# Layer 1 mixing: the first product of the second partial sum moves to the Scalar engine, with recounted semaphores and a reordered Vector step

A Trainium2 kernel in raw Bass, reviewed for correctness before it was run.

## The reference

~~~python
import numpy as np
import jax
import jax.numpy as jnp
def _softmax(x, axis=-1):
    return jax.nn.softmax(x, axis=axis)
def _gelu(x):
    return jax.nn.gelu(x, approximate=True)
def _silu(x):
    return jax.nn.silu(x)
def _sigmoid(x):
    return jax.nn.sigmoid(x)
def _layernorm(x, axis=-1, eps=1e-05):
    m = jnp.mean(x, axis=axis, keepdims=True)
    v = jnp.var(x, axis=axis, keepdims=True)
    return (x - m) / jnp.sqrt(v + eps)
def _scatter_add(tgt, idx, src, axis=0):
    return tgt.at[idx].add(src)
def _segment_sum(src, seg, n):
    return jax.ops.segment_sum(src, seg, n)
kernel_name = 'mk_cond_resid_d4_seqx_r4_b1aca9'
def setup_inputs(seed: int=0):
    np.random.seed(seed)
    _w = jnp.asarray
    def _rec_inputs():
        import jax
        import jax.numpy as jnp
        _rk = jax.random.key(seed)
        x = 7.22e-05 + 1 * jax.random.normal(jax.random.fold_in(_rk, 1), (64, 64, 256), jnp.float32)
        _lenS = 64 - jax.random.randint(jax.random.fold_in(_rk, 7), (64,), 0, max(1, 64 // 4) + 1, jnp.int32)
        _lenS2 = 64 - jax.random.randint(jax.random.fold_in(_rk, 8), (64,), 0, max(1, 64 // 4) + 1, jnp.int32)
        cond_8 = -0.104238 + 1.01173 * jax.random.normal(jax.random.fold_in(_rk, 11), (64, 8), jnp.float32)
        return (x, cond_8)
    x, cond_8 = _rec_inputs()
    def _L0_cond_setup():
        import jax, jax.numpy as jnp
        import numpy as np
        TOP_K = 2
        NUM_MOE_LAYERS = 12
        def _gemma_mlp(x, gate_w, up_w, down_w):
            g = jnp.einsum('bsh,hi->bsi', x, gate_w)
            u = jnp.einsum('bsh,hi->bsi', x, up_w)
            return jnp.einsum('bsi,ih->bsh', jax.nn.gelu(g, approximate=True) * u, down_w)
        key = jax.random.key(seed)
        ks = jax.random.split(key, 8)
        B, S, H, I, E = (32, 64, 256, 1024, 8)
        std = 0.02
        return {'x': jax.random.normal(ks[0], (B, S, H), jnp.float32), 'router_logits': jax.random.normal(ks[1], (B, E), jnp.float32), 'skill_gate': jax.random.normal(ks[2], (E, H, I), jnp.float32) * std, 'skill_up': jax.random.normal(ks[3], (E, H, I), jnp.float32) * std, 'skill_down': jax.random.normal(ks[4], (E, I, H), jnp.float32) * std, 'shared_gate': jax.random.normal(ks[5], (H, I), jnp.float32) * std, 'shared_up': jax.random.normal(ks[6], (H, I), jnp.float32) * std, 'shared_down': jax.random.normal(ks[7], (I, H), jnp.float32) * std}
    _L0_cond_all = _L0_cond_setup()
    _L0_cond_in = {k: v for k, v in _L0_cond_all.items() if k in ('skill_gate', 'skill_up', 'skill_down', 'shared_gate', 'shared_up', 'shared_down')}
    del _L0_cond_all
    def _L1_cond_setup():
        import jax, jax.numpy as jnp
        import numpy as np
        key = jax.random.key(seed)
        k1, k2, k3, k4, k5 = jax.random.split(key, 5)
        B, N, T, O, G = (32, 64, 256, 256, 8)
        x = jax.random.normal(k1, (B, N, T), dtype=jnp.float32)
        y = jax.random.uniform(k2, (B, G), dtype=jnp.float32)
        weight = jax.random.normal(k3, (G, O, T), dtype=jnp.float32) * (1.0 / np.sqrt(T))
        mask = jax.random.uniform(k4, (O, T), dtype=jnp.float32)
        bias = jax.random.normal(k5, (O,), dtype=jnp.float32)
        return {'x': x, 'y': y, 'weight': weight, 'mask': mask, 'bias': bias}
    _L1_cond_all = _L1_cond_setup()
    _L1_cond_in = {k: v for k, v in _L1_cond_all.items() if k in ('weight', 'mask', 'bias')}
    del _L1_cond_all
    def _L2_cond_setup():
        import jax, jax.numpy as jnp
        import numpy as np
        R = 16
        ALPHA = 32.0
        SCALING = ALPHA / R
        key = jax.random.key(seed)
        ks = jax.random.split(key, 6)
        B, T, C, O, E = (16, 375, 256, 256, 8)
        x = jax.random.normal(ks[0], (B, T, C), dtype=jnp.float32)
        w = jax.random.uniform(ks[1], (B, E), dtype=jnp.float32)
        W_base = jax.random.normal(ks[2], (O, C), dtype=jnp.float32) * 0.02
        b_base = jax.random.normal(ks[3], (O,), dtype=jnp.float32) * 0.02
        As = jax.random.normal(ks[4], (E, R, C), dtype=jnp.float32) * 0.02
        Bs = jax.random.normal(ks[5], (E, O, R), dtype=jnp.float32) * 0.02
        return {'x': x, 'w': w, 'W_base': W_base, 'b_base': b_base, 'As': As, 'Bs': Bs}
    _L2_cond_all = _L2_cond_setup()
    _L2_cond_in = {k: v for k, v in _L2_cond_all.items() if k in ('W_base', 'b_base', 'As', 'Bs')}
    del _L2_cond_all
    def _L3_cond_setup():
        import jax, jax.numpy as jnp
        import numpy as np
        B, S, D = (16, 512, 256)
        E, H = (8, 512)
        key = jax.random.key(seed)
        ks = jax.random.split(key, 8)
        scale = 0.02
        x = jax.random.normal(ks[0], (B, S, D), dtype=jnp.float32)
        opcode_onehot = jax.random.uniform(ks[1], (B, E), dtype=jnp.float32)
        W_up = jax.random.normal(ks[2], (E, H, D), dtype=jnp.float32) * scale
        b_up = jnp.zeros((E, H), dtype=jnp.float32)
        W_gate = jax.random.normal(ks[3], (E, H, D), dtype=jnp.float32) * scale
        b_gate = jnp.zeros((E, H), dtype=jnp.float32)
        W_down = jax.random.normal(ks[4], (E, D, H), dtype=jnp.float32) * scale
        b_down = jnp.zeros((E, D), dtype=jnp.float32)
        return {'x': x, 'opcode_onehot': opcode_onehot, 'W_up': W_up, 'b_up': b_up, 'W_gate': W_gate, 'b_gate': b_gate, 'W_down': W_down, 'b_down': b_down}
    _L3_cond_all = _L3_cond_setup()
    _L3_cond_in = {k: v for k, v in _L3_cond_all.items() if k in ('W_up', 'b_up', 'W_gate', 'b_gate', 'W_down', 'b_down')}
    del _L3_cond_all
    return {'x': x, 'cond_8': cond_8, 'L0_cond_skill_gate': _L0_cond_in['skill_gate'], 'L0_cond_skill_up': _L0_cond_in['skill_up'], 'L0_cond_skill_down': _L0_cond_in['skill_down'], 'L0_cond_shared_gate': _L0_cond_in['shared_gate'], 'L0_cond_shared_up': _L0_cond_in['shared_up'], 'L0_cond_shared_down': _L0_cond_in['shared_down'], 'L1_cond_weight': _L1_cond_in['weight'], 'L1_cond_mask': _L1_cond_in['mask'], 'L1_cond_bias': _L1_cond_in['bias'], 'L2_cond_W_base': _L2_cond_in['W_base'], 'L2_cond_b_base': _L2_cond_in['b_base'], 'L2_cond_As': _L2_cond_in['As'], 'L2_cond_Bs': _L2_cond_in['Bs'], 'L3_cond_W_up': _L3_cond_in['W_up'], 'L3_cond_b_up': _L3_cond_in['b_up'], 'L3_cond_W_gate': _L3_cond_in['W_gate'], 'L3_cond_b_gate': _L3_cond_in['b_gate'], 'L3_cond_W_down': _L3_cond_in['W_down'], 'L3_cond_b_down': _L3_cond_in['b_down']}
def reference(x, cond_8, L0_cond_skill_gate, L0_cond_skill_up, L0_cond_skill_down, L0_cond_shared_gate, L0_cond_shared_up, L0_cond_shared_down, L1_cond_weight, L1_cond_mask, L1_cond_bias, L2_cond_W_base, L2_cond_b_base, L2_cond_As, L2_cond_Bs, L3_cond_W_up, L3_cond_b_up, L3_cond_W_gate, L3_cond_b_gate, L3_cond_W_down, L3_cond_b_down):
    import jax
    import jax.numpy as jnp
    def _L0_cond_ref(x, router_logits, skill_gate, skill_up, skill_down, shared_gate, shared_up, shared_down):
        import jax, jax.numpy as jnp
        import numpy as np
        TOP_K = 2
        NUM_MOE_LAYERS = 12
        def _gemma_mlp(x, gate_w, up_w, down_w):
            g = jnp.einsum('bsh,hi->bsi', x, gate_w)
            u = jnp.einsum('bsh,hi->bsi', x, up_w)
            return jnp.einsum('bsi,ih->bsh', jax.nn.gelu(g, approximate=True) * u, down_w)
        B = x.shape[0]
        E = skill_gate.shape[0]
        rw = jax.nn.softmax(router_logits.astype(jnp.float32), axis=-1)
        w, sel = jax.lax.top_k(rw, TOP_K)
        w = w / w.sum(axis=-1, keepdims=True)
        w = w.astype(x.dtype)
        scale = 1.0 / NUM_MOE_LAYERS
        w = scale * w + (1.0 - scale) * jax.lax.stop_gradient(w)
        dense_w = jnp.zeros((B, E), x.dtype).at[jnp.arange(B)[:, None], sel].add(w)
        def step(acc, params):
            g, u, d, we = params
            return (acc + we[:, None, None] * _gemma_mlp(x, g, u, d), None)
        out, _ = jax.lax.scan(step, jnp.zeros_like(x), (skill_gate, skill_up, skill_down, dense_w.T))
        out = out + _gemma_mlp(x, shared_gate, shared_up, shared_down)
        return out
    def _L1_cond_ref(x, y, weight, mask, bias):
        import jax, jax.numpy as jnp
        import numpy as np
        masked_w = weight * mask[None, :, :]
        w_bot = jnp.einsum('bg,got->bot', y, masked_w)
        return jnp.einsum('bnt,bot->bno', x, w_bot) + bias
    def _L2_cond_ref(x, w, W_base, b_base, As, Bs):
        import jax, jax.numpy as jnp
        import numpy as np
        R = 16
        ALPHA = 32.0
        SCALING = ALPHA / R
        out = jnp.einsum('btc,oc->bto', x, W_base) + b_base
        h = jnp.einsum('btc,erc->bter', x, As)
        lora = jnp.einsum('bter,eor,be->bto', h, Bs, w)
        return out + lora * SCALING
    def _L3_cond_ref(x, opcode_onehot, W_up, b_up, W_gate, b_gate, W_down, b_down):
        import jax, jax.numpy as jnp
        import numpy as np
        B, S, D = (16, 512, 256)
        E, H = (8, 512)
        expert = jnp.argmax(opcode_onehot, axis=-1)
        wu, bu = (W_up[expert], b_up[expert])
        wg, bg = (W_gate[expert], b_gate[expert])
        wd, bd = (W_down[expert], b_down[expert])
        up = jnp.einsum('bsd,bhd->bsh', x, wu) + bu[:, None, :]
        gate = jnp.einsum('bsd,bhd->bsh', x, wg) + bg[:, None, :]
        hidden = jax.nn.silu(up) * gate
        out = jnp.einsum('bsh,bdh->bsd', hidden, wd) + bd[:, None, :]
        return out
    x = x + _L0_cond_ref(x, cond_8, L0_cond_skill_gate, L0_cond_skill_up, L0_cond_skill_down, L0_cond_shared_gate, L0_cond_shared_up, L0_cond_shared_down)
    x = x + _L1_cond_ref(x, cond_8, L1_cond_weight, L1_cond_mask, L1_cond_bias)
    x = x + _L2_cond_ref(x, cond_8, L2_cond_W_base, L2_cond_b_base, L2_cond_As, L2_cond_Bs)
    x = x + _L3_cond_ref(x, cond_8, L3_cond_W_up, L3_cond_b_up, L3_cond_W_gate, L3_cond_b_gate, L3_cond_W_down, L3_cond_b_down)
    return x
_drawn_inputs = setup_inputs
def setup_inputs(seed=0):
    import zlib
    import numpy as np
    out = dict(_drawn_inputs(seed))
    spreads = {'L3_cond_b_up': (0.0, 0.8), 'L3_cond_b_gate': (0.0, 0.8), 'L3_cond_b_down': (0.0, 0.1)}
    factors = {'L2_cond_b_base': 7.118}
    for name, (base, spread) in spreads.items():
        noise = np.random.default_rng([zlib.crc32(name.encode()), seed]).standard_normal(out[name].shape)
        drawn = base * np.exp(spread * noise) if base else spread * noise
        out[name] = jnp.asarray(drawn.astype(out[name].dtype))
    for name, factor in factors.items():
        out[name] = (out[name] * factor).astype(out[name].dtype)
    return out
~~~

## The kernel before

This version passed the check below.

Parts that the change does not touch are left out, as marked.

~~~python
from contextlib import ExitStack
import concourse.bass as bass
from concourse import mybir
F32 = mybir.dt.float32
F32R = mybir.dt.float32r
I32 = mybir.dt.int32
ALU = mybir.AluOpType
ACT = mybir.ActivationFunctionType
AX = mybir.AxisListType
P = 128
NB, S, D = 64, 64, 256
E = 8
DC = D // P
I0, I3 = 1024, 512
R, ALPHA = 16, 32.0
NSH = NB // 2
NR0 = (2 * NB + E) // 2
FIRST = 4
TURNLESS = 2 * (NSH - FIRST)
G0 = NSH + NR0
G3 = (NB + E) // 2
SLOTS0, SLOTS3 = 2 * NR0, 2 * G3
SLOTS = SLOTS0 + SLOTS3
PIECE = 1024
NRAW = 3
# ... lines 26 to 30 left out
NBIAS = 2 * I3 + D
BIASAT = NSH + EXP0 // D
NONE = NB
TOP_SCALE = 1.0 / 12
WARM_UP = 12
DMA_RING = 6144
STEP12 = 12 * E
STEP3 = STEP12 + 10
def build(nc, x, xT, cond, w0, w1, mask, b1, w2, b2, w3, b3, out):
    with ExitStack() as ctx:
        def sb(name, shape, dt=F32):
            return ctx.enter_context(nc.sbuf_tensor(name, shape, dt))
        def sem(name):
            return ctx.enter_context(nc.semaphore(name))
# ... lines 45 to 48 left out
        RS = sb("RS", [P, 4096], F32R)
        FS = sb("FS", [P, 2560])
# ... lines 51 to 55 left out
        weight0 = sb("weight0", [P, NR0])
        Y1 = sb("Y1", [P, NSH, E])
        is3 = sb("is3", [64, G3])
        place = sb("place", [1, SLOTS], I32)
# ... lines 60 to 67 left out
        XSET = [RS[:, at:at + 1024] for at in (0, 3072)]
# ... lines 69 to 80 left out
        x1 = [FS[:, 256:512], FS[:, 512:768]]
        x2 = [FS[:, 768:1024], FS[:, 1024:1280]]
        mixed = FS[:, 1280:1536]
        ranks = FS[:, 1536:1664]
        gathered = [FS[:, 0:256], FS[:, 256:512]]
# ... lines 86 to 103 left out
        bank = [ctx.enter_context(nc.psum_tensor(f"bank{k}", [P, 512], F32)) for k in range(8)]
        gate_ps, up_ps, turn_ps, out_ps = bank[0:2], bank[2:4], bank[4:6], bank[6:8]
        l1_ps, turnx_ps, turn1_ps, l2_ps, turnr_ps = bank[0:4], bank[4], bank[5], bank[6], bank[7]
        up3_ps, gate3_ps, turn3_ps, turnh_ps, out3_ps = bank[0], bank[1], bank[2], bank[3], bank[7]
        first_in = [sem(f"first_in{i}") for i in range(6)]
        first_hi, first_ready = sem("first_hi"), sem("first_ready")
        x_in_acc = sem("x_in_acc")
        cond_in, cond_wide_in = sem("cond_in"), sem("cond_wide_in")
        consts_made, bias_room, bias_in = sem("consts_made"), sem("bias_room"), sem("bias_in")
        zeros_made = sem("zeros_made")
        route_step = sem("route_step")
        route_max, route_exp, route_masks = sem("route_max"), sem("route_exp"), sem("route_masks")
        route_counts, route_slots, route_sums = sem("route_counts"), sem("route_slots"), sem("route_sums")
        route_read = sem("route_read")
        tables_ready = sem("tables_ready")
        raw_in = [sem(f"raw_in{k}") for k in range(NRAW)]
        raw_free = sem("raw_free")
        mask_in, masked = sem("mask_in"), sem("masked")
        split_step = sem("split_step")
        rows_step = sem("rows_step")
        biases_in = sem("biases_in")
        xraw_in = [sem(f"xraw_in{p}") for p in range(2)]
        xh_done, xl_done = sem("xh_done"), sem("xl_done")
        gate_done, up_done = sem("gate_done"), sem("up_done")
        gelu_done, hid_done, turn_done = sem("gelu_done"), sem("hid_done"), sem("turn_done")
        hh_done, hl_done = sem("hh_done"), sem("hl_done")
        down_done, acc_done = sem("down_done"), sem("acc_done")
        cross_done, x1_done, t1_done = sem("cross_done"), sem("x1_done"), sem("t1_done")
        x1h_done, x1l_done = sem("x1h_done"), sem("x1l_done")
        l1_done, mix_step, mix_last = sem("l1_done"), sem("mix_step"), sem("mix_last")
        mix_done = sem("mix_done")
        t2_done, x2h_done, x2l_done = sem("t2_done"), sem("x2h_done"), sem("x2l_done")
        base_done, ranks_done, turnr_done = sem("base_done"), sem("ranks_done"), sem("turnr_done")
        rh_done, rl_done, lora_done = sem("rh_done"), sem("rl_done"), sem("lora_done")
        kept_done = sem("kept_done")
        x3_done, spread_done = sem("x3_done"), sem("spread_done")
        gathered_done, t3_done = sem("gathered_done"), sem("t3_done")
        x3h_done, x3l_done, pick_done = sem("x3h_done"), sem("x3l_done"), sem("pick_done")
        up3_done, gate3_done = sem("up3_done"), sem("gate3_done")
        silu_done, hid3_done, turnh_done = sem("silu_done"), sem("hid3_done"), sem("turnh_done")
        h3h_done, h3l_done = sem("h3h_done"), sem("h3l_done")
        down3_done = sem("down3_done")
        y_done = sem("y_done")
        out_done = [sem(f"out_done{p}") for p in range(2)]
        block = ctx.enter_context(nc.Block())
        @block.sync
        def _(sp):
            def load_x(g, p, shared=False):
                for j in range(2):
                    if shared:
                        b = 2 * g + j
                    else:
                        b = sp.value_load(source0[0:1, bass.ds(2 * (g - NSH) + j, 1)], min_val=0, max_val=NB - 1)
                    dst = xraw[p].rearrange("p (c j s) -> p c j s", c=DC, j=2)[:, :, j, :]
                    sp.dma_start(dst, xT[bass.ds(b, 1)].rearrange("a p c s -> p (a c) s")).then_inc(xraw_in[p], 16)
            def home_x(pair):
                for j in range(2):
                    src = x.rearrange("(t j) s d -> t j s d", j=2)[bass.ds(2 * pair, 2), j]
                    sp.dma_start(acc[S * j:S * (j + 1), bass.ds(2 * pair, 2), :],
                                 src.rearrange("t s d -> s t d")).then_inc(x_in_acc, 16)
            def first_piece(i):
# ... lines 165 to 178 left out
            for j in range(2):
                sp.dma_start(Y1[S * j:S * (j + 1), :, :],
                             cond.rearrange("(t j) e -> j t e", j=2)[j:j + 1].broadcast_to([S, NSH, E]))\
                    .then_inc(cond_wide_in, 16)
# ... lines 183 to 197 left out
            with sp.Fori(0, G3 // 2) as pair:
                for k in range(2):
                    g = 2 * pair + k
                    sp.wait_ge(y_done, g + 1)
                    for j in range(2):
                        b = sp.value_load(dest3[0:1, bass.ds(2 * g + j, 1)], min_val=0, max_val=NB + SLOTS3 - 1)
                        sp.dma_start(out[bass.ds(b, 1)].rearrange("a s d -> (a s) d"),
                                     result[k][S * j:S * (j + 1), :]).then_inc(out_done[k], 16)
            for k in range(2):
                sp.wait_ge(out_done[k], 32 * (G3 // 2))
        @block.gpsimd
        def _(pool):
            def iota(dst, pattern, base, per_partition):
                return pool.iota(dst, pattern=pattern, base=base, channel_multiplier=per_partition,
                                 allow_small_or_imprecise_dtypes=True)
            iota(iota_slot, [[1, SLOTS0]], 0, 0)
# ... lines 214 to 324 left out
        def _(pe):
# ... lines 326 to 350 left out
            SHARED = -1
# ... lines 352 to 374 left out
            def down(g, p, h, e, n2, first=False):
# ... lines 376 to 384 left out
                for c in range(4):
                    wh, wl = weights(at + c * D, D)
                    pe.matmul(ps, chunk(hh[h], c), wh, start=(h == 0 and c == 0), stop=False)
                    pe.matmul(ps, chunk(hh[h], c), wl, start=False, stop=False)
                    mm = pe.matmul(ps, chunk(hl[h], c), wh, start=False, stop=(h == 1 and c == 3))
                mm.then_inc(down_done, 1)
            def quarter_at(q, part):
                within = 2 * D if part == 2 else 2 * P
                return (q // 2) * HALF0 + part * PIECE + (q % 2) * within
            def two_groups(xset, lo_, c):
                t = XSET[xset].rearrange("p (g k n) -> p g k n", g=2, n=P)
                return t[:, :, DC * lo_ + c, :]
            def up_gate_shared(g, xset, q):
                n2 = 2 * g + q
# ... lines 399 to 409 left out
            def down_shared(g, q):
# ... lines 411 to 414 left out
                for p in range(2):
                    for j in range(2):
                        at, tokens = quarter_at(q, 2) + j * D, chunk(hh[q % 2], 2 * j + p)
                        tokens_lo = chunk(hl[q % 2], 2 * j + p)
                        ps = out_ps[p][:, 0:D]
                        pe.matmul(ps, tokens, Wh[:, at:at + D], start=(q == 0 and j == 0), stop=False)
                        pe.matmul(ps, tokens, Wl[:, at:at + D], start=False, stop=False)
                        mm = pe.matmul(ps, tokens_lo, Wh[:, at:at + D], start=False, stop=(q == 3 and j == 1))
                mm.then_inc(down_done, 1)
            def pair_shared(g, xset, first=False):
# ... lines 425 to 438 left out
            def group(g, p, n=3, e=None, before=None, xset=1, after_shared=False):
                e = load_expert(g) if e is None else e
                up_gate(g, p, 0, e, 2 * g, first=n < 1, xset=xset)
                if after_shared:
                    down_shared(g - 2, 2)
                elif n > 0:
                    before = load_expert(g - 1) if before is None else before
                    turn(1, 2 * g - 1, first=n < 2)
# ... lines 447 to 451 left out
                if after_shared:
                    down_shared(g - 2, 3)
                elif n > 0:
                    down(g - 1, 1 - p, 1, before, 2 * g - 1, first=n < 3)
            pe.wait_ge(consts_made, 2)
# ... lines 457 to 465 left out
            with pe.Fori(0, (NSH - FIRST - 4) // 4) as four:
                pair_shared(4 * four + FIRST + 2, 0)
                pair_shared(4 * four + FIRST + 4, 1)
            pair_shared(NSH - 2, 0)
            pe.wait_ge(tables_ready, 1)
            group(NSH, 0, after_shared=True)
            group(NSH + 1, 1)
            with pe.Fori(NSH // 2 + 1, G0 // 2) as pair:
                group(2 * pair, 0)
                group(2 * pair + 1, 1)
            last = load_expert(G0 - 1)
            turn(1, 2 * G0 - 1)
            down(G0 - 1, 1, 0, last, 2 * G0 - 2)
            down(G0 - 1, 1, 1, last, 2 * G0 - 1)
            def turn_x(t, ps):
                for c in range(DC):
                    mm = pe.transpose(chunk(ps, c), chunk(t, c), ident[:, :])
                return mm
            def turn_x1(i, p, first=False):
                pe.wait_ge(x1_done, i + 1)
                if first:
                    pe.wait_ge(hl_done, 2 * G0)
                else:
                    pe.wait_ge(x1l_done, i)
                turn_x(x1[p], turn1_ps).then_inc(t1_done, 1)
            def layer1(i, p, k, first=False):
                if k == 0:
                    pe.wait_ge(x1l_done, i + 1)
                if not first:
                    if k < 3:
                        pe.wait_ge(mix_step, 8 * i + 2 * k - 5)
                    else:
                        pe.wait_ge(mix_done, i)
                at = [L1AT + c * E * D + k * 512 for c in range(DC)]
                product(l1_ps[k][:, :], [(chunk(x1h[p], c), chunk(x1l[p], c), Wh[:, at[c]:at[c] + 512],
                                          Wl[:, at[c]:at[c] + 512]) for c in range(DC)]).then_inc(l1_done, 1)
            def base(i, p, first=False):
                pe.wait_ge(x2l_done, i + 1)
                if not first:
                    pe.wait_ge(x3_done, i)
                n = D + E * R
                at = [L2AT + c * n for c in range(DC)]
                product(l2_ps[:, 0:n], [(chunk(x2h[p], c), chunk(x2l[p], c), Wh[:, at[c]:at[c] + n],
                                         Wl[:, at[c]:at[c] + n]) for c in range(DC)]).then_inc(base_done, 1)
            def turn_ranks(i, first=False):
                pe.wait_ge(ranks_done, i + 1)
                if not first:
                    pe.wait_ge(rl_done, i)
                pe.transpose(turnr_ps[:, 0:P], ranks, ident[:, :]).then_inc(turnr_done, 1)
            def lora(i):
                pe.wait_ge(rl_done, i + 1)
                at = L2AT + 3 * D
                for ah, w in ((rh, Wh), (rh, Wl), (rl, Wh)):
                    mm = pe.matmul(l2_ps[:, 0:D], ah, w[:, at:at + D], start=False, stop=(ah is rl),
                                   skip_group_check=True)
                mm.then_inc(lora_done, 1)
            def turn_x2(i, p, first=False):
                pe.wait_ge(mix_done, i + 1)
                if not first:
                    pe.wait_ge(x2l_done, i)
                turn_x(x2[p], turnx_ps).then_inc(t2_done, 1)
            pe.sem_inc(down3_done, 1)
            turn_x1(0, 0, first=True)
            pe.wait_ge(split_step, STEP3)
            pe.wait_ge(acc_done, G0)
            def step(i, p, before=True, after=True, first=False, second=False):
                layer1(i, p, 0, first=first)
                layer1(i, p, 1, first=first)
                if before and not second:
                    lora(i - 2)
                if before:
                    turn_x2(i - 1, 1 - p, first=second)
                if after:
                    turn_x1(i + 1, 1 - p)
                layer1(i, p, 2, first=first)
                if before:
                    base(i - 1, 1 - p, first=second)
                layer1(i, p, 3, first=first)
                if before:
                    turn_ranks(i - 1, first=second)
            step(0, 0, before=False, first=True)
            step(1, 1, second=True)
            with pe.Fori(1, NSH // 2 - 1) as pair:
                step(2 * pair, 0)
# ... lines 550 to 557 left out
            def turn_x3(i, p, first=False):
                pe.wait_ge(gathered_done, i + 1)
                if first:
                    pe.wait_ge(mix_done, NSH)
                else:
                    pe.wait_ge(x3l_done, i)
                turn_x(gathered[p], turn3_ps).then_inc(t3_done, 1)
            def load_expert3(i):
                return pe.value_load(turn3[0:1, bass.ds(i, 1)], min_val=0, max_val=E - 1)
            def up_gate3(i, p, e, first=False):
                at = (e % 4) * EXP3
# ... lines 569 to 589 left out
            def down3(i, p, e, first=False):
# ... lines 591 to 602 left out
                mm.then_inc(down3_done, 1)
            def step3(i, p, before=True, after=True, after2=True, first=False, second=False):
                if before:
                    e_before = load_expert3(i - 1)
# ... lines 607 to 619 left out
            step3(0, 0, before=False, first=True)
            step3(1, 1, second=True)
            with pe.Fori(1, G3 // 2 - 1) as pair:
                step3(2 * pair, 0)
# ... lines 624 to 628 left out
        def _(act):
# ... lines 630 to 633 left out
            def split_x(g, p, free=None, xset=1):
                act.wait_ge(xraw_in[p], 16 * (g - p) + 32)
                if free is not None:
                    act.wait_ge(up_done, free)
                act.activation(xh[xset][p], xraw[p], ACT.Copy).then_inc(xh_done, 1)
            def gelu(h, n2, first=False):
                act.wait_ge(gate_done, n2 + 1)
# ... lines 641 to 643 left out
            def hidden_hi(h, n2, first=False, skipped=0):
                act.wait_ge(turn_done, n2 + 1 - skipped)
                if not first:
                    act.wait_ge(down_done, n2 - 1)
                act.activation(hh[h], turn_ps[h][:, :], ACT.Copy).then_inc(hh_done, 1)
            def hidden_hi_shared(h, n2):
                act.wait_ge(hid_done, n2 + 1)
                act.wait_ge(down_done, n2 - 1)
                act.activation(hh[h], hid[h], ACT.Copy).then_inc(hh_done, 1)
            def pair_shared(g, xset, first=False, last=False):
                gelu(0, 2 * g)
# ... lines 655 to 663 left out
            def group(g, p, n=3, after=1, skipped=TURNLESS, xset=1, after_shared=False):
                gelu(0, 2 * g, first=n < 1)
                if after_shared:
                    hidden_hi_shared(1, 2 * g - 1)
                elif n > 0:
                    hidden_hi(1, 2 * g - 1, first=n < 2, skipped=skipped)
                if after == 1:
                    split_x(g + 1, 1 - p, free=None if n < 1 else 2 * g, xset=xset)
                elif after == 2:
                    for k in range(2):
                        split_x(g + 1 + k, k)
                gelu(1, 2 * g + 1, first=n < 1)
                hidden_hi(0, 2 * g, first=n < 1, skipped=skipped)
            def first_piece(i):
                act.wait_ge(first_in[i], 16)
                act.activation(Wh[:, i * PIECE:(i + 1) * PIECE], first_raw[i], ACT.Copy).then_inc(first_hi, 1)
            first_piece(0)
            split_x(0, 0, xset=0)
# ... lines 682 to 694 left out
                pair_shared(4 * four + FIRST + 2, 0)
                pair_shared(4 * four + FIRST + 4, 1)
            pair_shared(NSH - 2, 0, last=True)
            group(NSH, 0, after_shared=True)
            group(NSH + 1, 1)
            with act.Fori(NSH // 2 + 1, G0 // 2 - 1) as pair:
                group(2 * pair, 0)
                group(2 * pair + 1, 1)
            group(G0 - 2, 0)
            group(G0 - 1, 1, after=0)
            hidden_hi(1, 2 * G0 - 1, skipped=TURNLESS)
            def hi(arrived, count, dst, src, done, free=None, freed=None):
                act.wait_ge(arrived, count)
                if free is not None:
                    act.wait_ge(free, freed)
                act.activation(dst, src, ACT.Copy).then_inc(done, 1)
            def at_place(t, half, b):
                return t[half, bass.ds(b, 1), :].rearrange("p a d -> p (a d)")
            halves = (slice(0, S), slice(S, P))
            def cross_over(i, first=False):
                if not first:
                    act.wait_ge(x1_done, i)
                for j in range(2):
                    op = act.activation(cross[halves[j], :], at_place(acc, halves[1 - j], NSH + i), ACT.Copy)
                op.then_inc(cross_done, 1)
            def spread(i):
                act.wait_ge(x3_done, i + 1)
                for j in range(2):
                    op = act.activation(at_place(acc, halves[1 - j], NSH + i), at_place(acc, halves[j], i), ACT.Copy)
                op.then_inc(spread_done, 1)
            def step(i, p, before=True, after=True, after2=True, first=False, second=False, third=False):
                if before and not second:
                    hi(turnr_done, i - 1, rh, turnr_ps[:, 0:P], rh_done,
                       *((None, None) if third else (lora_done, i - 2)))
                if after2:
                    cross_over(i + 2)
                if before:
                    hi(t2_done, i, x2h[1 - p], turnx_ps[:, 0:D], x2h_done,
                       *((None, None) if second or third else (base_done, i - 2)))
                if after:
                    hi(t1_done, i + 2, x1h[1 - p], turn1_ps[:, 0:D], x1h_done,
                       *((None, None) if first else (l1_done, 4 * i)))
                if before and not second:
                    spread(i - 2)
            act.wait_ge(acc_done, G0)
            cross_over(0, first=True)
            cross_over(1)
            hi(t1_done, 1, x1h[0], turn1_ps[:, 0:D], x1h_done)
            step(0, 0, before=False, first=True)
            step(1, 1, second=True)
            step(2, 0, third=True)
            step(3, 1)
            with act.Fori(2, NSH // 2 - 1) as pair:
                step(2 * pair, 0)
                step(2 * pair + 1, 1)
            step(NSH - 2, 0, after2=False)
            step(NSH - 1, 1, after=False, after2=False)
            hi(turnr_done, NSH - 1, rh, turnr_ps[:, 0:P], rh_done, lora_done, NSH - 2)
            hi(t2_done, NSH, x2h[1], turnx_ps[:, 0:D], x2h_done, base_done, NSH - 2)
            hi(turnr_done, NSH, rh, turnr_ps[:, 0:P], rh_done, lora_done, NSH - 1)
            spread(NSH - 2)
            spread(NSH - 1)
            def gather(i, p, first=False):
                batches = [act.value_load(place[0:1, bass.ds(SLOTS0 + 2 * i + j, 1)], min_val=0, max_val=NONE)
                           for j in range(2)]
                if first:
# ... lines 761 to 763 left out
                for j, b in enumerate(batches):
                    op = act.activation(gathered[p][halves[j], :], at_place(acc, halves[j], b), ACT.Copy)
                op.then_inc(gathered_done, 1)
            def pick(i, p, first=False):
                if not first:
                    act.wait_ge(down3_done, i)
                act.activation(pick3[:, p, :], is3[:, bass.ds(i, 1)].broadcast_to([64, P]), ACT.Copy)\
                    .then_inc(pick_done, 1)
            def silu(i, first=False):
# ... lines 773 to 775 left out
                act.activation(act3, up3_ps[:, :], ACT.Silu).then_inc(silu_done, 1)
            def step3(i, p, before=True, after=True, after2=True, first=False, second=False):
                if before:
                    hi(turnh_done, i, h3h, turnh_ps[:, :], h3h_done,
                       *((None, None) if second else (down3_done, i)))
                if after2:
                    gather(i + 2, p)
# ... lines 783 to 790 left out
            step3(0, 0, before=False, first=True)
            step3(1, 1, second=True)
            with act.Fori(1, G3 // 2 - 1) as pair:
                step3(2 * pair, 0)
# ... lines 795 to 799 left out
        def _(dve):
# ... lines 801 to 805 left out
            TT, TS, STT = dve.tensor_tensor, dve.tensor_scalar, dve.scalar_tensor_tensor
            eid = small[:, 0:E]
            colb = small[:, 8:9]
            def col(k):
                return small[:, k:k + 1]
            m1, i1, m2, i2, nm1, ssum, w1c, w2c, rc, pos1, pos2, pos3 = (
                col(k) for k in (16, 19, 20, 21, 17, 18, 22, 23, 24, 25, 26, 27))
# ... lines 813 to 817 left out
            def first_of(values, top, index, mask):
                done(TS(junk, values, top, None, ALU.is_ge))
                done(TT(junk, junk, eid, ALU.mult))
                done(dve.tensor_reduce(index, junk, AX.X, ALU.min))
                done(TS(mask, eid, index, None, ALU.is_equal))
            def route_choose():
                dve.wait_ge(cond_in, 16)
                done(dve.tensor_reduce(m1, condt, AX.X, ALU.max))
                TS(nm1, m1, -1.0, None, ALU.mult).then_inc(route_max, 1)
                dve.wait_ge(consts_made, 2)
                first_of(condt, m1, i1, M1)
                done(STT(cond2, M1, -3.0e38, condt, ALU.mult, ALU.add))
                done(dve.tensor_reduce(m2, cond2, AX.X, ALU.max))
                first_of(cond2, m2, i2, M2)
                TT(Mt, M1, M2, ALU.add)
                dve.tensor_copy(M3, M1).then_inc(route_masks, 1)
            def blocks(k):
                return small[:, k:k + 16].rearrange("b (a e) -> b a e", a=2)
            def route_weights():
                dve.wait_ge(route_exp, 1)
# ... lines 838 to 911 left out
            def route_tables():
# ... lines 913 to 916 left out
                for j in range(2):
                    half = slice(S * j, S * (j + 1))
                    dve.tensor_copy(weight0[half, :], turn_ps[0][half, SLOTS + j:SLOTS + SLOTS0:2])
                TS(batch, turn_ps[0][0:1, 0:SLOTS], float(NONE), None, ALU.add).then_inc(route_read, 1)
                dve.wait_ge(route_read, 2)
                TS(source0[:, :], batch[:, 0:SLOTS0], float(NB - 1), None, ALU.min)
# ... lines 923 to 953 left out
            def add_shared(g, p, pairs=False):
                dve.wait_ge(down_done, 2 * (g - p) + 4 if pairs else 2 * g + 2)
                dve.wait_ge(x_in_acc, 16 * (g - p) + 32)
                at = acc[:, bass.ds(g, 1), :].rearrange("p a d -> p (a d)")
                TT(at, out_ps[p][:, 0:D], at, ALU.add).then_inc(acc_done, 1)
            def add_pair(g):
                for p in range(2):
                    add_shared(g + p, p, pairs=True)
            def pair_shared(g, xset, first=False, last=False):
# ... lines 963 to 969 left out
                for q in range(1, 4):
                    hidden(q % 2, 2 * g + q, turned=2 * g if first and q == 1 else None)
                    hidden_lo_shared((q - 1) % 2, 2 * g + q - 1)
                    if q == 1:
# ... lines 974 to 977 left out
            def add(g, p):
                batches = [dve.value_load(place[0:1, bass.ds(2 * (g - NSH) + j, 1)], min_val=0, max_val=NONE)
                           for j in range(2)]
                dve.wait_ge(down_done, 2 * g + 2)
                dve.wait_ge(acc_done, g)
                for j, b in enumerate(batches):
                    half = slice(S * j, S * (j + 1))
                    at = acc[half, bass.ds(b, 1), :].rearrange("p a d -> p (a d)")
                    op = STT(at, out_ps[p][half, 0:D], weight0[half, bass.ds(g - NSH, 1)], at, ALU.mult, ALU.add)
                op.then_inc(acc_done, 1)
            def group(g, p, n=3, after=1, add_before=add, skipped=TURNLESS, xset=1, after_shared=False):
                for h in range(2):
                    hidden(h, 2 * g + h, turned=None if after_shared or n < 1 else 2 * g + h - 1 - skipped)
                    if h == 0:
                        if after_shared:
                            hidden_lo_shared(1, 2 * g - 1)
                        elif n > 0:
                            hidden_lo(1, 2 * g - 1)
                        if after == 1:
                            split_x(g + 1, 1 - p, xset=xset)
                        elif after == 2:
                            for k in range(2):
                                split_x(g + 1 + k, k)
                    else:
                        hidden_lo(0, 2 * g)
                if after_shared:
                    add_pair(g - 2)
                elif n > 0:
                    add_before(g - 1, 1 - p)
            def first_piece(n, i):
# ... lines 1008 to 1032 left out
            route_tables()
            with dve.Fori(1, (NSH - FIRST - 4) // 4) as four:
                pair_shared(4 * four + FIRST + 2, 0)
                pair_shared(4 * four + FIRST + 4, 1)
            pair_shared(NSH - 2, 0, last=True)
            group(NSH, 0, after_shared=True)
            dve.wait_ge(zeros_made, 1)
            group(NSH + 1, 1)
            with dve.Fori(NSH // 2 + 1, G0 // 2 - 1) as pair:
                group(2 * pair, 0)
                group(2 * pair + 1, 1)
            group(G0 - 2, 0)
            group(G0 - 1, 1, after=0)
            hidden_lo(1, 2 * G0 - 1)
            add(G0 - 1, 1)
            def home(i):
                return acc[:, bass.ds(i, 1), :].rearrange("p a d -> p (a d)")
            def join(i, p, first=False):
                dve.wait_ge(cross_done, i + 1)
                if first:
                    dve.wait_ge(acc_done, G0)
                else:
                    dve.wait_ge(t1_done, i - 1)
                TT(x1[p], cross, home(i), ALU.add).then_inc(x1_done, 1)
            def mix_start(i, p, first=False):
                if not first:
                    dve.wait_ge(t2_done, i - 1)
                    dve.wait_ge(kept_done, i - 1)
                TT(x2[p], x1[p], b1s, ALU.add).then_inc(mix_step, 1)
            def mix(i, p, k):
                for q in range(2):
                    y = Y1[:, bass.ds(i, 1), 2 * k + q]
                    ps = l1_ps[k][:, q * D:(q + 1) * D]
                    if k == 0 and q == 0:
                        dve.wait_ge(l1_done, 4 * i + 1)
                        dve.wait_ge(mix_step, 8 * i + 1)
                    if k == 0 and q == 1:
                        TS(mixed, ps, y, None, ALU.mult).then_inc(mix_step, 1)
                        return
                    if q == 0:
                        dve.wait_ge(l1_done, 4 * i + k + 1)
                    if k < 3:
                        sum_ = (x2[p], mixed)[q]
                        if k > 0:
                            dve.wait_ge(mix_step, 8 * i + 2 * k + q)
                        STT(sum_, ps, y, sum_, ALU.mult, ALU.add).then_inc(mix_step, 1)
                    else:
                        if q == 0:
                            dve.wait_ge(mix_step, 8 * i + 8)
                        else:
                            dve.wait_ge(mix_last, i + 1)
                        STT(x2[p], ps, y, x2[p], ALU.mult, ALU.add).then_inc(mix_last if q == 0 else mix_done, 1)
            def mix_sums(i, p):
                dve.wait_ge(mix_step, 8 * i + 7)
                TT(x2[p], x2[p], mixed, ALU.add).then_inc(mix_step, 1)
            def lo(i, dst, src, hi, hi_done, done_):
                dve.wait_ge(hi_done, i)
                TT(dst, src, hi.bitcast(F32), ALU.subtract).then_inc(done_, 1)
            def weigh(i):
                dve.wait_ge(base_done, i + 1)
                if not (isinstance(i, int) and i == 0):
                    dve.wait_ge(turnr_done, i)
                y = Y1[:, bass.ds(i, 1), :].rearrange("p a e -> p (a e)").unsqueeze(2).broadcast_to([P, E, R])
                STT(ranks.rearrange("p (e r) -> p e r", e=E), l2_ps[:, D:D + E * R].rearrange("p (e r) -> p e r", e=E),
                    ALPHA / R, y, ALU.mult, ALU.mult).then_inc(ranks_done, 1)
            def ranks_lo(i):
                lo(i + 1, rl, turnr_ps[:, 0:P], rh, rh_done, rl_done)
            def keep(i, p):
                dve.wait_ge(mix_done, i + 1)
                TT(home(i), x2[p], b2s, ALU.add).then_inc(kept_done, 1)
            def finish2(i):
                dve.wait_ge(lora_done, i + 1)
                dve.wait_ge(kept_done, i + 1)
                TT(home(i), l2_ps[:, 0:D], home(i), ALU.add).then_inc(x3_done, 1)
            def step(i, p, before=True, after=True, after2=True, first=False, second=False):
                if before:
                    keep(i - 1, 1 - p)
                mix_start(i, p, first=first or second)
                if before and not second:
                    ranks_lo(i - 2)
                mix(i, p, 0)
                mix(i, p, 1)
                if before and not second:
                    finish2(i - 2)
                if before:
                    lo(i, x2l[1 - p], turnx_ps[:, 0:D], x2h[1 - p], x2h_done, x2l_done)
                if after:
                    lo(i + 2, x1l[1 - p], turn1_ps[:, 0:D], x1h[1 - p], x1h_done, x1l_done)
                mix(i, p, 2)
                if before:
                    weigh(i - 1)
                mix_sums(i, p)
                if after2:
                    join(i + 2, p)
                mix(i, p, 3)
            dve.wait_ge(cond_wide_in, 32)
            dve.wait_ge(biases_in, 32)
            join(0, 0, first=True)
            join(1, 1, first=True)
            lo(1, x1l[0], turn1_ps[:, 0:D], x1h[0], x1h_done, x1l_done)
            step(0, 0, before=False, first=True)
            step(1, 1, second=True)
            with dve.Fori(1, NSH // 2 - 1) as pair:
                step(2 * pair, 0)
                step(2 * pair + 1, 1)
            step(NSH - 2, 0, after2=False)
            step(NSH - 1, 1, after=False, after2=False)
            keep(NSH - 1, 1)
            ranks_lo(NSH - 2)
            finish2(NSH - 2)
            lo(NSH, x2l[1], turnx_ps[:, 0:D], x2h[1], x2h_done, x2l_done)
            weigh(NSH - 1)
            ranks_lo(NSH - 1)
            finish2(NSH - 1)
            def hidden3(i, first=False):
                dve.wait_ge(silu_done, i + 1)
                dve.wait_ge(gate3_done, i + 1)
                if not first:
                    dve.wait_ge(turnh_done, i)
                TT(hid3, gate3_ps[:, :], act3, ALU.mult).then_inc(hid3_done, 1)
            def finish3(i, p, first=False):
                batches = [dve.value_load(place[0:1, bass.ds(SLOTS0 + 2 * i + j, 1)], min_val=0, max_val=NONE)
                           for j in range(2)]
                dve.wait_ge(down3_done, i + 2)
                if not first:
                    dve.wait_ge(out_done[p], 16 * (i - p))
                for j, b in enumerate(batches):
                    half = slice(S * j, S * (j + 1))
                    op = TT(result[p][half, :], out3_ps[half, 0:D],
                            acc[half, bass.ds(b, 1), :].rearrange("p a d -> p (a d)"), ALU.add)
                op.then_inc(y_done, 1)
            def step3(i, p, before=True, after=True, first=False, early=False):
# ... lines 1165 to 1184 left out
def kernel(x, cond_8, L0_cond_skill_gate, L0_cond_skill_up, L0_cond_skill_down, L0_cond_shared_gate,
# ... lines 1186 to 1191 left out
    def rows(w):
        w = np.asarray(w)
        return np.swapaxes(w.reshape(*w.shape[:-2], w.shape[-2] // P, P, w.shape[-1]), -3, -2)
    x = np.asarray(x)
    gate = rows(np.concatenate([np.asarray(L0_cond_shared_gate)[None], np.asarray(L0_cond_skill_gate)]))
# ... lines 1197 to 1224 left out
    aps = {k: nc.dram_tensor(f"in_{k}", v.shape, mybir.dt.from_np(v.dtype), kind="ExternalInput").ap()
           for k, v in ins.items()}
    out = nc.dram_tensor("out_rows", (NB + SLOTS3, S, D), F32, kind="ExternalOutput").ap()
# ... lines 1228 to 1231 left out
~~~

## The change

The Vector engine carries most of the work in the layer-1/layer-2 pipeline, so one of its per-step operations is moved to the Scalar engine. `first_mixed` writes `mixed` from the second half of `l1_ps[0]`, scaled by the per-partition gate weight in `Y1`, and signals a new semaphore `mixed_done`. `mix_step` then advances 7 per step instead of 8, and every wait on it is recounted. `finish2` moves behind the two `lo` calls so that the low halves needed by the Tensor engine are ready earlier.

~~~diff
--- before.py
+++ after.py
@@ -130,8 +130,9 @@
         down_done, acc_done = sem("down_done"), sem("acc_done")
         cross_done, x1_done, t1_done = sem("cross_done"), sem("x1_done"), sem("t1_done")
         x1h_done, x1l_done = sem("x1h_done"), sem("x1l_done")
         l1_done, mix_step, mix_last = sem("l1_done"), sem("mix_step"), sem("mix_last")
+        mixed_done = sem("mixed_done")
         mix_done = sem("mix_done")
         t2_done, x2h_done, x2l_done = sem("t2_done"), sem("x2h_done"), sem("x2l_done")
         base_done, ranks_done, turnr_done = sem("base_done"), sem("ranks_done"), sem("turnr_done")
         rh_done, rl_done, lora_done = sem("rh_done"), sem("rl_done"), sem("lora_done")
@@ -492,9 +493,11 @@
                 if k == 0:
                     pe.wait_ge(x1l_done, i + 1)
                 if not first:
                     if k < 3:
-                        pe.wait_ge(mix_step, 8 * i + 2 * k - 5)
+                        pe.wait_ge(mix_step, 7 * i + 2 * k - 5)
+                        if k == 0:
+                            pe.wait_ge(mixed_done, i)
                     else:
                         pe.wait_ge(mix_done, i)
                 at = [L1AT + c * E * D + k * 512 for c in range(DC)]
                 product(l1_ps[k][:, :], [(chunk(x1h[p], c), chunk(x1l[p], c), Wh[:, at[c]:at[c] + 512],
@@ -721,12 +724,19 @@
                 act.wait_ge(x3_done, i + 1)
                 for j in range(2):
                     op = act.activation(at_place(acc, halves[1 - j], NSH + i), at_place(acc, halves[j], i), ACT.Copy)
                 op.then_inc(spread_done, 1)
+            def first_mixed(i, first=False):
+                act.wait_ge(l1_done, 4 * i + 1)
+                if not first:
+                    act.wait_ge(mix_step, 7 * i)
+                act.activation(mixed, l1_ps[0][:, D:2 * D], ACT.Copy, scale=Y1[:, bass.ds(i, 1), 1])\
+                    .then_inc(mixed_done, 1)
             def step(i, p, before=True, after=True, after2=True, first=False, second=False, third=False):
                 if before and not second:
                     hi(turnr_done, i - 1, rh, turnr_ps[:, 0:P], rh_done,
                        *((None, None) if third else (lora_done, i - 2)))
+                first_mixed(i, first=first)
                 if after2:
                     cross_over(i + 2)
                 if before:
                     hi(t2_done, i, x2h[1 - p], turnx_ps[:, 0:D], x2h_done,
@@ -1059,32 +1069,24 @@
                     dve.wait_ge(t2_done, i - 1)
                     dve.wait_ge(kept_done, i - 1)
                 TT(x2[p], x1[p], b1s, ALU.add).then_inc(mix_step, 1)
             def mix(i, p, k):
+                dve.wait_ge(l1_done, 4 * i + k + 1)
                 for q in range(2):
+                    if k == 0 and q == 1:
+                        break
                     y = Y1[:, bass.ds(i, 1), 2 * k + q]
-                    ps = l1_ps[k][:, q * D:(q + 1) * D]
-                    if k == 0 and q == 0:
-                        dve.wait_ge(l1_done, 4 * i + 1)
-                        dve.wait_ge(mix_step, 8 * i + 1)
-                    if k == 0 and q == 1:
-                        TS(mixed, ps, y, None, ALU.mult).then_inc(mix_step, 1)
-                        return
-                    if q == 0:
-                        dve.wait_ge(l1_done, 4 * i + k + 1)
-                    if k < 3:
-                        sum_ = (x2[p], mixed)[q]
-                        if k > 0:
-                            dve.wait_ge(mix_step, 8 * i + 2 * k + q)
-                        STT(sum_, ps, y, sum_, ALU.mult, ALU.add).then_inc(mix_step, 1)
+                    sum_ = mixed if k < 3 and q == 1 else x2[p]
+                    if (k, q) == (1, 1):
+                        dve.wait_ge(mixed_done, i + 1)
+                    elif (k, q) == (3, 1):
+                        dve.wait_ge(mix_last, i + 1)
                     else:
-                        if q == 0:
-                            dve.wait_ge(mix_step, 8 * i + 8)
-                        else:
-                            dve.wait_ge(mix_last, i + 1)
-                        STT(x2[p], ps, y, x2[p], ALU.mult, ALU.add).then_inc(mix_last if q == 0 else mix_done, 1)
+                        dve.wait_ge(mix_step, 7 * i + {(0, 0): 1, (1, 0): 2, (2, 0): 3, (2, 1): 4, (3, 0): 7}[k, q])
+                    signal = mix_step if k < 3 else (mix_last, mix_done)[q]
+                    STT(sum_, l1_ps[k][:, q * D:(q + 1) * D], y, sum_, ALU.mult, ALU.add).then_inc(signal, 1)
             def mix_sums(i, p):
-                dve.wait_ge(mix_step, 8 * i + 7)
+                dve.wait_ge(mix_step, 7 * i + 6)
                 TT(x2[p], x2[p], mixed, ALU.add).then_inc(mix_step, 1)
             def lo(i, dst, src, hi, hi_done, done_):
                 dve.wait_ge(hi_done, i)
                 TT(dst, src, hi.bitcast(F32), ALU.subtract).then_inc(done_, 1)
@@ -1111,14 +1113,14 @@
                 if before and not second:
                     ranks_lo(i - 2)
                 mix(i, p, 0)
                 mix(i, p, 1)
-                if before and not second:
-                    finish2(i - 2)
                 if before:
                     lo(i, x2l[1 - p], turnx_ps[:, 0:D], x2h[1 - p], x2h_done, x2l_done)
                 if after:
                     lo(i + 2, x1l[1 - p], turn1_ps[:, 0:D], x1h[1 - p], x1h_done, x1l_done)
+                if before and not second:
+                    finish2(i - 2)
                 mix(i, p, 2)
                 if before:
                     weigh(i - 1)
                 mix_sums(i, p)
~~~

## The check

The check is the build for the chip, then a run in the instruction-level simulator with its race detector on. The run must end, and the outputs must be finite and agree with the reference within bounds. The ways it can end:

A. it passes
B. a data race: two accesses to the same memory (SBUF, PSUM or DRAM) that nothing orders, a PSUM bank conflict among them
C. a semaphore race: a wait that different increments can meet, or an increment or clear that is not ordered with a wait and can change what the wait sees
D. deadlock or hang: instructions wait on each other for ever, whether the build finds the cycle, the simulator stops, or the run times out
E. NaN or inf turns up in an output or on the way
F. wrong values: finite, but they differ from the reference by more than the check allows
G. a read of memory that was never written or still holds another tile's data, or an access out of bounds
H. the build refuses the kernel: no space, an operand or instruction that the hardware rules do not allow, or a check of the builder such as low-precision accumulation
I. the chip stops the program with an error

## The review, before the run

**`mix_step` counts.** One step now increments it in this order:
- `mix_start` gives 1, and (0,0) gives 2.
- (1,0) and (1,1) give 3 and 4.
- (2,0) and (2,1) give 5 and 6.
- `mix_sums` gives 7.

The Vector waits match. (0,0) needs 1, (1,0) needs 2, (2,0) needs 3, (2,1) needs 4, `mix_sums` needs 6 and (3,0) needs 7. (1,1) takes `mixed` through `mixed_done >= i + 1`. All increments come from one in-order engine, as before.

**Reuse of the layer-1 banks by PE.** `7 * i + 2 * k - 5` gives 7(i-1)+2, +4 and +6 for k = 0, 1, 2. These are the last Vector reads of banks 0, 1 and 2 in the previous step. Bank 0 has a second reader now, and `pe.wait_ge(mixed_done, i)` covers it. Bank 3 still waits on `mix_done`. Safe.

**`mixed` (FS[:, 1280:1536]).** ACT overwrites it after `mix_step >= 7 * i`, which is `mix_sums(i-1)`, its last reader. At i = 0, `l1_done >= 1` follows PE's `x1l_done` wait, and so the end of Vector's earlier phase. Safe.

**`Y1` read by ACT.** ACT has no wait on `cond_wide_in`. Vector waits for 32 before the first `join`. That reaches ACT through `x1l_done`, PE and `l1_done`. Safe.

**Bank 0 in the last layer.** `up3_ps` takes the bank again. The last ACT read reaches PE through `mixed_done`, the Vector chain and `mix_done`. Safe.

**Deadlock.** `first_mixed(i)` needs PE's `layer1(i, 0)` and Vector's `mix_sums(i-1)`. Neither needs an ACT operation placed later than it. The moved `finish2(i-2)` now sits behind `lo` of x1 for i+1, which needs `turn_x1(i+1)`. PE issues that before `base(i-1)`, its own waiter on `x3_done`. No cycle.

**Operands and numerics.** The scale is a `[P, 1]` fp32 slice with a register offset, and Copy with a scale is one fp32 multiply. All 32 steps call `first_mixed`.

**Bank 0 between ACT and DVE: the least trusted place.** In step i, ACT runs `act.activation(mixed, l1_ps[0][:, D:2 * D], ACT.Copy, ...)`. DVE runs the (0,0) operation on `l1_ps[0][:, 0:D]`. Each `l1_ps[k]` is one 2 KiB bank, so these are two column ranges of the same bank on all 128 partitions.

ACT waits for `l1_done >= 4i+1` and `mix_step >= 7i`. DVE waits for `l1_done >= 4i+1` and `mix_step >= 7i+1`. The DVE read raises `mix_step` to 7i+2, which ACT does not wait for. `mixed_done` is awaited by DVE only in `(k, q) == (1, 1)`, after its own bank-0 read. Nothing orders the two reads in either direction.

At i = 0 they also very likely meet in time. `first_mixed(0, first=True)` waits only for `l1_done >= 1`. DVE has only `mix_start(0)` to finish while PE runs the bank's product. The same increment then releases both engines. In later steps `ranks_lo(i-2)` waits for `rh_done` from the ACT copy just before `first_mixed(i)`. That orders DVE behind that copy but not behind `first_mixed`.

The PSUM page of the Trainium skill says that accesses by two different engines to one bank and 32-partition quadrant collide. It includes ScalarE reads against VectorE reads and disjoint columns. The old code kept both reads of bank 0 on DVE. Elsewhere in the layer-1/layer-2 pipeline, ACT and DVE share a bank only in sequence: `hi` copies `turn1_ps`, `turnx_ps` or `turnr_ps`, and `lo` waits for its semaphore first.

A repair is to make the DVE (0,0) operation wait for `mixed_done >= i + 1`, or ACT wait for `mix_step >= 7i+2`. Putting the two halves in different banks would also do it.

The remaining doubt is whether the detector counts a read against a read.

Chances: A 20%, B 71%, C 2%, D 1%, E 0.5%, F 1%, G 0.5%, H 3%, I 1%.

Forecast: B

## The result

The version failed with a data race.

~~~text
PsumBankConflict: PSUM bank conflict (core 0): DVE READ(bank0) and the earlier Activation READ(bank0) both use PSUM bank 0, partitions 0-31, and nothing orders them: the earlier instruction is Activation instruction #514 and engine DVE is only synchronized with Activation instructions through #513. Two engines may not access one 2048-byte PSUM bank within the same 32-partition quadrant at the same time, reads included and whether or not their bytes overlap (here partitions 0-127 on Activation and 0-127 on DVE): the bank is one single-ported RAM per partition and the hardware does not arbitrate. On trn2 the NEFF runs to completion and NRT reports TRAINIUM_NC_ERROR_TYPE_PSUM_COLLISION (NRT_EXEC_COMPLETED_WITH_ERR, code 1004), a colliding read can return corrupted data and a colliding Activation or DVE write is mostly dropped; measured for every pairing of a PE write, an Activation read or write and a DVE read or write in one block, clean across quadrants and across banks. Order the two with a semaphore wait, or put them on different banks. (neuron-cc's scheduler fences such pairs, in a pass concourse does not run; Tile serializes the accesses to each PSUM bank.)
Prior Instruction I-5012 : ACT Activation wait:S[l1_done]>=1 out=[dt.float32@FS_set+1280:[[2560, 128], [1, 256]]] in=[dt.float32@bank0_set+256:[[512, 128], [1, 256]], 0, dt.float32@Y1_set+1:[[256, 128], [8, 1]], 0] func=ActivationFunctionType.Copy  update:S[mixed_done]++1
Current Instruction I-6564 : DVE TensorScalarPtr wait:S[mix_step]>=1 out=[dt.float32@FS_set+768:[[2560, 128], [1, 256]]] in=[dt.float32@bank0_set:[[512, 128], [1, 256]], dt.float32@Y1_set:[[256, 128], [8, 1]], dt.float32@FS_set+768:[[2560, 128], [1, 256]]] op0=AluOpType.mult reverse0=False op1=AluOpType.add reverse1=False apply_transpose=False is_tensor_scalar_addr=False is_scalar_tensor_tensor=True is_tensor_tensor_scan=False negate_second_output=False  update:S[mix_step]++1
~~~

## The repair

A later version passed the same check. Against the failing version:

~~~diff
--- before.py
+++ after.py
@@ -489,20 +489,18 @@
                 else:
                     pe.wait_ge(x1l_done, i)
                 turn_x(x1[p], turn1_ps).then_inc(t1_done, 1)
             def layer1(i, p, k, first=False):
                 if k == 0:
                     pe.wait_ge(x1l_done, i + 1)
                 if not first:
                     if k < 3:
                         pe.wait_ge(mix_step, 7 * i + 2 * k - 5)
-                        if k == 0:
-                            pe.wait_ge(mixed_done, i)
                     else:
                         pe.wait_ge(mix_done, i)
                 at = [L1AT + c * E * D + k * 512 for c in range(DC)]
                 product(l1_ps[k][:, :], [(chunk(x1h[p], c), chunk(x1l[p], c), Wh[:, at[c]:at[c] + 512],
                                           Wl[:, at[c]:at[c] + 512]) for c in range(DC)]).then_inc(l1_done, 1)
             def base(i, p, first=False):
                 pe.wait_ge(x2l_done, i + 1)
                 if not first:
                     pe.wait_ge(x3_done, i)
@@ -1064,29 +1062,30 @@
                 else:
                     dve.wait_ge(t1_done, i - 1)
                 TT(x1[p], cross, home(i), ALU.add).then_inc(x1_done, 1)
             def mix_start(i, p, first=False):
                 if not first:
                     dve.wait_ge(t2_done, i - 1)
                     dve.wait_ge(kept_done, i - 1)
                 TT(x2[p], x1[p], b1s, ALU.add).then_inc(mix_step, 1)
             def mix(i, p, k):
-                dve.wait_ge(l1_done, 4 * i + k + 1)
+                if k == 0:
+                    dve.wait_ge(mixed_done, i + 1)
+                else:
+                    dve.wait_ge(l1_done, 4 * i + k + 1)
                 for q in range(2):
                     if k == 0 and q == 1:
                         break
                     y = Y1[:, bass.ds(i, 1), 2 * k + q]
                     sum_ = mixed if k < 3 and q == 1 else x2[p]
-                    if (k, q) == (1, 1):
-                        dve.wait_ge(mixed_done, i + 1)
-                    elif (k, q) == (3, 1):
+                    if (k, q) == (3, 1):
                         dve.wait_ge(mix_last, i + 1)
-                    else:
+                    elif (k, q) != (1, 1):
                         dve.wait_ge(mix_step, 7 * i + {(0, 0): 1, (1, 0): 2, (2, 0): 3, (2, 1): 4, (3, 0): 7}[k, q])
                     signal = mix_step if k < 3 else (mix_last, mix_done)[q]
                     STT(sum_, l1_ps[k][:, q * D:(q + 1) * D], y, sum_, ALU.mult, ALU.add).then_inc(signal, 1)
             def mix_sums(i, p):
                 dve.wait_ge(mix_step, 7 * i + 6)
                 TT(x2[p], x2[p], mixed, ALU.add).then_inc(mix_step, 1)
             def lo(i, dst, src, hi, hi_done, done_):
                 dve.wait_ge(hi_done, i)
                 TT(dst, src, hi.bitcast(F32), ALU.subtract).then_inc(done_, 1)
~~~

## Which parts matter

Each of these was run through the same check:

- only the part of the repair at lines 498 to 499 (from `if k == 0:`) of the failing version: failed with a data race, as before
- only the part of the repair at lines 1073 to 1073 (from `dve.wait_ge(l1_done, 4 * i + k + 1)`) of the failing version: passed the check
- only the part of the repair at lines 1079 to 1083 (from `if (k, q) == (1, 1):`) of the failing version: failed with a data race, as before

## Why

The fault is a pair of reads of PSUM bank 0 that no semaphore orders. The change splits the bank's two halves between two engines. ACT takes the upper half in `first_mixed`, with `act.activation(mixed, l1_ps[0][:, D:2 * D], ACT.Copy, ...)`. DVE keeps the lower half as the (0, 0) operation of `mix`. `l1_ps` is `bank[0:4]`, and each bank tensor is `[P, 512]` in F32, 2048 bytes per partition. Both halves therefore lie in one bank on all 128 partitions.

The tool's two instructions belong to trip i = 0.
- The ACT instruction waits for `l1_done>=1`, which is `4 * i + 1` at i = 0. It reads `bank0_set+256` with `Y1_set+1` as scale.
- The DVE instruction waits for `mix_step>=1`, which is `7 * i + 1` at i = 0. It reads `bank0_set` with `Y1_set`.

Order of events:
1. PE finishes `layer1(0, 0, 0)` and raises `l1_done` to 1.
2. That value satisfies ACT's wait and also DVE's `dve.wait_ge(l1_done, 4 * i + k + 1)`.
3. DVE's other wait, `mix_step >= 1`, is met by its own `mix_start`.
4. ACT signals `mixed_done` when it completes, but DVE waits for that only at `(k, q) == (1, 1)`, after its bank-0 read.
5. In the other direction, the non-first `first_mixed` waits for `mix_step >= 7i`, while the DVE read raises it to 7i + 2. The first call skips this wait altogether.

DVE's last link to ACT before this point is `lo(1, x1l[0], ...)`, which waits on `x1h_done`. That semaphore is raised by the `hi` call directly before ACT enters `step(0, 0, ...)`. This fits the message that DVE is synchronized "through #513" while the read is #514.

The old code read both halves on DVE, so the two reads were not by two engines.

The line that repairs it is in `mix`. For k = 0, `dve.wait_ge(mixed_done, i + 1)` replaces the wait on `l1_done`. The run with only this part passed. It is a cure: DVE starts its bank-0 read only after ACT's read has completed, and the count i + 1 holds on every trip. Dropping the `l1_done` wait loses nothing, because ACT waits for `l1_done >= 4i + 1` before it raises `mixed_done`. No new race opens at the next trip, where ACT waits for `mix_step >= 7(i + 1)`, past the (0, 0) read.

The other two parts only remove waits, and each alone failed as before.
- With the new wait, the `mixed_done` wait at (1, 1) is redundant, because DVE already passed it at k = 0.
- PE's `mixed_done` wait is redundant as well. It waits for `mix_step >= 7(i - 1) + 2`, which DVE raises only after `mixed_done >= i`. Even in the failing version PE's `x1l_done >= i + 1` wait implied it, because DVE raises that count in step i - 1 after its `mixed_done >= i` wait at (1, 1).

The moved `finish2` stays in the passing version, so it is not the cause.

The message shows only the first conflict, at i = 0. By reading, the same pair is unordered on later trips, but no run isolates them. Making ACT wait for `mix_step >= 7i + 2`, or putting the halves in separate banks, was not run.

## On a chip

Yes, it could do harm on a chip: if the two reads overlap in time they raise `PSUM_COLLISION`, the run completes with status 1004, and colliding reads mostly return wrong data, so `mixed` or `x2` could be corrupted. This rests on the Trainium skill's PSUM page, which measured ScalarE reads against VectorE reads at disjoint columns of one bank and quadrant; no chip run of this kernel is shown, and whether the reads overlap depends on timing.

## The review in hindsight

The review forecast B and named the pair the tool reported: ACT's read of `l1_ps[0][:, D:2 * D]` against DVE's (0,0) read of `l1_ps[0][:, 0:D]`. The deciding step was to stop treating disjoint columns as separate memory. It then listed the waits on both sides and concluded "Nothing orders the two reads in either direction." Checking both directions mattered: `mixed_done` is awaited too late, and `mix_step >= 7i` is too low.

Its first proposed repair, making the (0,0) operation wait for `mixed_done >= i + 1`, is the part that passed alone.

It kept 20% for a pass on the doubt "whether the detector counts a read against a read". The message settles that with "reads included". The remark that the reads "very likely meet in time" was not needed for the checker's verdict, which speaks of missing order.

## What to carry to other kernels

When one operation moves from one engine to another, list every PSUM bank that it shares with operations left behind, because the bank is then accessed by two engines. Treat a bank on a 32-partition quadrant as one resource: two reads by different engines conflict even when their columns do not overlap. Two engines released by the same producer semaphore are not ordered with each other by that release, so where they share a bank one must wait for the other's completion before it touches the bank, not merely before it uses the result.
